# A change to a kernel

A Trainium2 kernel in raw Bass. Each change is traced through the code before it is run; then its result is given, and at the end why.

## The inputs

From the reference program:

~~~python
kernel_name = 'mk_gnn_resnorm_d2_gnn_r8_0d7f06'
~~~

The reference program's inputs, by name, type and shape:

~~~text
x: float32 [12500, 128]
src: int32 [212500]
dst: int32 [212500]
edge_attr_128: float32 [212500, 128]
L0_gnn_WQ: float32 [128, 128]
L0_gnn_WK: float32 [128, 128]
L0_gnn_WV: float32 [128, 128]
L0_gnn_WE: float32 [128, 128]
L0_gnn_bn_gamma: float32 [128]
L0_gnn_bn_beta: float32 [128]
L1_gnn_W: float32 [128, 128]
L1_gnn_att_src: float32 [128]
L1_gnn_att_dst: float32 [128]
L1_gnn_bias_gat: float32 [128]
L1_gnn_W1: float32 [128, 128]
L1_gnn_b1: float32 [128]
L1_gnn_g1: float32 [128]
L1_gnn_be1: float32 [128]
L1_gnn_W2: float32 [128, 128]
L1_gnn_b2: float32 [128]
L1_gnn_g2: float32 [128]
L1_gnn_be2: float32 [128]
~~~

## The kernel

This version passes the check below. Parts that the changes do not touch are left out, as marked.

~~~python
from contextlib import ExitStack
import concourse.bass as bass
from concourse import mybir
F32 = mybir.dt.float32
I32 = mybir.dt.int32
ALU = mybir.AluOpType
ACT = mybir.ActivationFunctionType
AX = mybir.AxisListType.X
P = 128
D = 128
H = 8
DH = D // H
N = 12500
E = 212500
G = 512
NG = -(-N // G)
NP = NG * G
T = G // P
CE = 512
K = CE // P
U, V = 4, 8
NC = -(-(-(-E // CE)) // V) * V
CR = 104
CJ = NC // CR
W = 64
SG = N // NG
ROW1 = 132
LAST = E - (NC - 1) * CE
# ... lines 29 to 34 left out
LEAD = 2
# ... lines 36 to 38 left out
SLOPE = 0.2
# ... lines 40 to 44 left out
    def __init__(self, eng, sem, start=0):
        self.eng, self.sem, self.start, self.n = eng, sem, start, 0
# ... lines 47 to 53 left out
    for sem in sems:
# ... lines 55 to 71 left out
def over_chunks(eng, body, last, slots):
    turns = last // slots - 1
# ... lines 74 to 76 left out
    for c in range(turns * slots, last):
# ... lines 78 to 92 left out
def window_base(nc, eng, m, c, j):
    base = eng.value_load(m["base_row"][0:1, bass.ds(c, 1)], min_val=0, max_val=N - 1)
    return nc.s_assert_within(base + j * W, 0, N - 1, skip_runtime_bounds_check_because="j*64 is at most the chunk's "
                              "largest destination less base[c]")
def at(i, n):
    return bass.ds(i * n, n)
# ... lines 99 to 105 left out
def build(nc, x, src, dst_rows, dst_cols, edges, weights, vectors, out):
    with ExitStack() as ctx:
        def sb(name, shape, dt=F32):
            return ctx.enter_context(nc.sbuf_tensor(name, shape, dt))
# ... lines 110 to 117 left out
        m["den_rows"] = dram("den_rows", [H, NP])
        m["inv_rows"] = dram("inv_rows", [H, NP])
# ... lines 120 to 128 left out
        m["ident"] = sb("ident", [P, P])
        m["iota"] = sb("iota", [P, W])
# ... lines 131 to 143 left out
def prologue(nc, m, dst_rows, dst_cols, weights, vectors):
    with ExitStack() as ctx:
        sem = lambda name: counted(nc, ctx, m, name)
        sb = lambda name, shape, dt=F32: ctx.enter_context(nc.sbuf_tensor(name, shape, dt))
# ... lines 148 to 150 left out
        rows = m["acc"][0:CR, 0, 0:CJ * CE].rearrange("p (j e) -> p j e", e=CE)
        low = m["acc"][0:CR, 1, 0:CJ * CE].rearrange("p (j e) -> p j e", e=CE)
        rows_i = m["acc"][0:CR, 2, 0:CJ * CE].bitcast(I32).rearrange("p (j e) -> p j e", e=CE)
        cols_i = m["acc"][:, 0, CJ * CE:CJ * CE + NC * K].bitcast(I32).rearrange("p (c k) -> p c k", k=K)
# ... lines 155 to 163 left out
        def _(sp):
# ... lines 165 to 170 left out
            sp.dma_start(m["base_row"][0:1, 0:NC], m["base_table"].unsqueeze(0)).then_inc(base_back, 16)
            sp.dma_start(m["base_row"][FAR_ROW:FAR_ROW + 1, 0:NC], m["far_table"].unsqueeze(0)).then_inc(base_back, 16)
# ... lines 173 to 180 left out
        def _(pool):
            nc.gpsimd.memset(m["ident"][:], 0.0).then_inc(ident_zero, 1)
            pool.wait_ge(ident_zero, 1)
            nc.gpsimd.affine_select(out=m["ident"][:], in_=m["ident"][:], compare_op=ALU.not_equal, fill=1.0,
                                    base=0, pattern=[[-1, P]], channel_multiplier=1).then_inc(made, 1)
            nc.gpsimd.iota(m["iota"][:], pattern=[[1, W]], base=0, channel_multiplier=0,
                           allow_small_or_imprecise_dtypes=True).then_inc(made, 1)
            nc.gpsimd.iota(m["shifts"][:], pattern=[[W, SHIFTS]], base=0, channel_multiplier=0,
# ... lines 189 to 192 left out
        def _(dve):
# ... lines 194 to 196 left out
            do(nc.vector.tensor_scalar(low, rows, 0.0, FAR, ALU.is_lt, ALU.mult))
# ... lines 198 to 207 left out
            do(nc.vector.tensor_tensor(m["dst_local"][:], m["dst_local"][:],
                                       base_all[:].unsqueeze(2).to_broadcast([P, NC, K]), ALU.subtract))
# ... lines 210 to 213 left out
def project(nc, m, x):
    with ExitStack() as ctx:
        sem = lambda name: counted(nc, ctx, m, name)
        sb = lambda name, shape, dt=F32: ctx.enter_context(nc.sbuf_tensor(name, shape, dt))
        ps = lambda name, shape: ctx.enter_context(nc.psum_tensor(name, shape, F32))
        x_in = [sem(f"x_in{s}") for s in range(4)]
        stored = [sem(f"qkv_stored{s}") for s in range(2)]
        turned, copied, kept = sem("x_turned"), sem("xt_copied"), sem("xt_kept")
        projected, q_out, kv_out = sem("projected"), sem("q_out"), sem("kv_out")
        xn = sb("xn", [P, 4, T, D])
        xt = sb("xt", [P, 2, G])
        q = sb("q", [P, 2, T, D])
        kv = sb("kv", [P, 2, T, 2 * D])
        ps_xt = ps("ps_xt", [P, 2, G])
        ps_qkv = ps("ps_qkv", [P, T, G])
        xg = x.rearrange("(g k p) d -> g p k d", k=T, p=P)
# ... lines 230 to 234 left out
        def _(sp):
            lead(sp, [*stored], DMA_LEAD)
            for s in range(4):
                sp.dma_start(xn[:, s], xg[s]).then_inc(x_in[s], 16)
            def body(g, s):
                if exists(g + 4):
                    sp.wait_ge(turned, g + 1)
                    sp.dma_start(xn[:, s], row(xg, g + 4)).then_inc(x_in[s], 16)
# ... lines 243 to 250 left out
        def _(pe):
            lead(pe, [projected], LEAD)
            def turn_x(g, s):
# ... lines 254 to 256 left out
                for k in range(T):
                    mm = nc.tensor.transpose(ps_xt[:, s % 2, at(k, P)], xn[:, s, k], m["ident"][:])
                mm.then_inc(turned, 1)
            turn_x(0, 0)
            def body(g, s):
                if exists(g + 1):
                    turn_x(g + 1, (s + 1) % 4)
                pe.wait_ge(copied, g + 1)
                for half in range(2):
                    pe.wait_ge(kv_out, g * 2 + half + LEAD - 1)
                    pe.wait_ge(q_out, g * 2 + half + LEAD - 1)
                    for k in (2 * half, 2 * half + 1):
                        mm = nc.tensor.matmul(ps_qkv[:, k, 0:3 * D], xt[:, s % 2, at(k, P)], wqkv, start=True, stop=True)
                    mm.then_inc(projected, 1)
            over_groups_ahead(pe, body, 4)
        @block.scalar
        def _(act):
            lead(act, [q_out], LEAD)
            def copy_x(g, s):
# ... lines 276 to 278 left out
                nc.scalar.activation(xt[:, s], ps_xt[:, s], ACT.Identity).then_inc(copied, 1)
            copy_x(0, 0)
            def body(g, s):
# ... lines 282 to 284 left out
                for half in range(2):
                    tiles = slice(2 * half, 2 * half + 2)
                    act.wait_ge(projected, g * 2 + half + 1 + LEAD)
                    nc.scalar.activation(q[:, s, tiles], ps_qkv[:, tiles, 0:D], ACT.Identity,
                                         scale=DH ** -0.5).then_inc(q_out, 1)
            over_groups_ahead(act, body)
        @block.vector
        def _(dve):
            lead(dve, [kept, kv_out], LEAD)
            def body(g, s):
                dve.wait_ge(copied, g + 1)
                nc.vector.tensor_copy(m["acc"][:, 2, at(g, G)], ps_xt[:, s]).then_inc(kept, 1)
# ... lines 297 to 302 left out
def edges0(nc, m, src, edges):
    with ExitStack() as ctx:
        sem = lambda name: counted(nc, ctx, m, name)
        sb = lambda name, shape, dt=F32: ctx.enter_context(nc.sbuf_tensor(name, shape, dt))
        ps = lambda name, shape: ctx.enter_context(nc.psum_tensor(name, shape, F32))
        src_in = [sem(f"src_in{i}") for i in range(V)]
        edge_in = [sem(f"edge_in{u}") for u in range(U)]
        kv_in = m["rows_in"][0:U]
# ... lines 311 to 317 stand in the diff
        kv = sb("kv_g", [P, U, K, 2 * D])
        hot = sb("hot", [P, U, K, W])
        hott = sb("hott", [W, 2, CE])
# ... lines 321 to 330 stand in the diff
        @block.sync
        def _(sp):
            def load_src(c, i):
                sp.dma_start(idx[:, i], row(src_c, c)).then_inc(src_in[i], 16)
            def load_edges(c, u):
                sp.dma_start(eat[:, u], edges[bass.ds(c, 1)].rearrange("a d e -> d (a e)")).then_inc(edge_in[u], 16)
            def load_window(c, u):
# ... lines 338 to 365 left out
            def body(c, i, peeled):
                pool.wait_ge(summed, c + 1 + LEAD)
                gather(c + U, (i + U) % V)
            over_chunks(pool, body, NC - U, V)
        @block.tensor
        def _(pe):
# ... lines 372 to 381 stand in the diff
                pe.wait_ge(edge_in[u], landed(c, u, 32, U))
                if not first:
                    pe.wait_ge(gated, c - 1 + LEAD)
                for k in range(K):
                    nc.tensor.matmul(ps_eh[:, b, k], eat[:, u, at(k, P)], m["w"][:, WE], start=True, stop=True)
                pe.wait_ge(copied, c + 1 + LEAD)
                for k in range(K):
                    mm = nc.tensor.matmul(ps_q[:, b, k], hott[:, b, at(k, P)], qw[:, u], start=True, stop=True)
# ... lines 390 to 395 stand in the diff
                for k in range(K):
                    mm = nc.tensor.matmul(ps_sum[:, b, W:2 * W], pex[:, b, k], hot[:, u, k],
                                          start=(k == 0), stop=(k == K - 1))
                mm.then_inc(summed, 1)
            turn(0, 0)
            turn(1, 1)
# ... lines 402 to 408 left out
            over_chunks(pe, body, NC, U)
        @block.scalar
        def _(act):
            lead(act, [copied], LEAD)
            def copy_out(c, u, first=False):
                b = u % 2
# ... lines 415 to 428 stand in the diff
            def body(c, u, peeled):
                if not (peeled and c + 2 >= NC):
                    copy_out(c + 2, (u + 2) % U)
                if not (peeled and c + 1 >= NC):
                    weigh(c + 1, (u + 1) % U)
            over_chunks(act, body, NC, U)
        @block.vector
        def _(dve):
            lead(dve, [gated, added], LEAD)
            def one_hot(c, u):
# ... lines 439 to 445 stand in the diff
                flat = lambda v: v.rearrange("p k d -> p (k d)")
                dve.wait_ge(spread, c + 1 + LEAD)
                dve.wait_ge(kv_in[u], landed(c, u, 16 * K, U))
                nc.vector.tensor_tensor(prod[:].rearrange("p (k d) -> p k d", d=D), ps_q[:, b],
                                        kv[:, u, :, 0:D], ALU.mult).then_inc(mult, 1)
                dve.wait_ge(mult, c * 2 + 1)
                nc.vector.tensor_tensor(prod[:], prod[:], flat(ps_eh[:, b]), ALU.mult).then_inc(gated, 1)
                dve.wait_ge(gated, c + 1 + LEAD)
                nc.vector.tensor_reduce(score[:, b], prod[:].rearrange("p (h d) -> p h d", d=DH), AX,
                                        ALU.add).then_inc(mult, 1)
                dve.wait_ge(mult, c * 2 + 2)
                nc.vector.tensor_scalar(score[:, b], score[:, b], CLIP, -CLIP, ALU.min, ALU.max).then_inc(scored, 1)
            def value(c, u):
# ... lines 459 to 465 stand in the diff
                window = acc[:, 0:2, bass.ds(base, W)]
                dve.wait_ge(summed, c + 1 + LEAD)
                dve.wait_ge(added, c + LEAD)
                nc.vector.tensor_tensor(window, window, ps_sum[:, b, 0:2 * W].rearrange("p (a w) -> p a w", w=W),
# ... lines 470 to 476 stand in the diff
            attend(0, 0)
            value(0, 0)
            def body(c, u, peeled):
                if not (peeled and c + 3 >= NC):
                    one_hot(c + 3, (u + 3) % U)
                if not (peeled and c + 1 >= NC):
# ... lines 483 to 487 left out
def far_windows0(nc, m, src, edges):
    with ExitStack() as ctx:
        sem = lambda name: counted(nc, ctx, m, name)
        sb = lambda name, shape, dt=F32: ctx.enter_context(nc.sbuf_tensor(name, shape, dt))
        ps = lambda name, shape: ctx.enter_context(nc.psum_tensor(name, shape, F32))
        src_in, edge_in, kv_in = sem("far0_src_in"), sem("far0_edge_in"), sem("far0_kv_in")
        hot_ready, turned, copied = sem("far0_hot_ready"), sem("far0_turned"), sem("far0_copied")
        spread, scored, weighed = sem("far0_spread"), sem("far0_scored"), sem("far0_weighed")
        valued, summed, added, step = sem("far0_valued"), sem("far0_summed"), sem("far0_added"), sem("far0_step")
        idx = sb("far0_idx", [P, K], I32)
        eat = sb("far0_eat", [P, CE])
# ... lines 499 to 501 left out
        hot = sb("far0_hot", [P, K, W])
        hott = sb("far0_hott", [W, CE])
        prod, score, pex = sb("far0_prod", [P, K, D]), sb("far0_score", [P, K * H]), sb("far0_pex", [P, K, D])
        ps_hott = ps("far0_ps_hott", [P, CE])
        ps_eh, ps_q, ps_sum = ps("far0_ps_eh", [P, K, D]), ps("far0_ps_q", [P, K, D]), ps("far0_ps_sum", [P, CE])
# ... lines 507 to 528 left out
        def _(pe):
            def body(c, j, visit):
# ... lines 531 to 533 left out
                for k in range(K):
                    mm = nc.tensor.transpose(ps_hott[0:W, at(k, P)], hot[:, k], m["ident"][:])
                mm.then_inc(turned, 1)
                pe.wait_ge(copied, visit)
                alone(pe, m["passed"])
                for k in range(K):
                    nc.tensor.matmul(ps_q[:, k], hott[:, at(k, P)], qw[:], start=True, stop=True)
                for k in range(K):
                    mm = nc.tensor.matmul(ps_eh[:, k], eat[:, at(k, P)], m["w"][:, WE], start=True, stop=True)
                mm.then_inc(spread, 1)
                pe.wait_ge(valued, visit)
                alone(pe, m["passed"])
                for k in range(K):
                    nc.tensor.matmul(ps_sum[:, 0:W], kv[:, k, D:2 * D], hot[:, k], start=(k == 0), stop=(k == K - 1))
                for k in range(K):
                    mm = nc.tensor.matmul(ps_sum[:, W:2 * W], pex[:, k], hot[:, k], start=(k == 0), stop=(k == K - 1))
                mm.then_inc(summed, 1)
            over_far_windows(pe, m, body)
        @block.scalar
        def _(act):
            def body(c, j, visit):
                act.wait_ge(turned, visit)
                nc.scalar.copy(hott[:], ps_hott[0:W, :]).then_inc(copied, 1)
                act.wait_ge(scored, visit)
                nc.scalar.activation(pex[:].rearrange("p k (h d) -> p (k h) d", d=DH),
                                     score[:].unsqueeze(2).to_broadcast([P, K * H, DH]), ACT.Exp).then_inc(weighed, 1)
            over_far_windows(act, m, body)
        @block.vector
        def _(dve):
            dve.sem_inc(step, 4)
            def body(c, j, visit):
                do = Steps(dve, step, visit * 4).ordered
                do(nc.vector.tensor_tensor(nodes[:], m["iota"][:], m["shifts"][:, bass.ds(j, 1)].to_broadcast([P, W]),
                                           ALU.add))
                nc.vector.tensor_tensor(hot[:], m["dst_local"][:, bass.ds(c, 1), :].rearrange("p a k -> p (a k)")
                                        .unsqueeze(2).to_broadcast([P, K, W]),
                                        nodes[:].unsqueeze(1).to_broadcast([P, K, W]),
# ... lines 571 to 573 left out
                do(nc.vector.tensor_tensor(prod[:], ps_q[:], kv[:, :, 0:D], ALU.mult))
                do(nc.vector.tensor_tensor(prod[:], prod[:], ps_eh[:], ALU.mult))
                do(nc.vector.tensor_reduce(score[:], prod[:].rearrange("p k (h d) -> p (k h) d", d=DH), AX, ALU.add))
                nc.vector.tensor_scalar(score[:], score[:], CLIP, -CLIP, ALU.min, ALU.max).then_inc(scored, 1)
                dve.wait_ge(weighed, visit)
                values = kv[:, :, D:2 * D]
                nc.vector.tensor_tensor(values, values, pex[:], ALU.mult).then_inc(valued, 1)
# ... lines 581 to 583 left out
                nc.vector.tensor_tensor(window, window, ps_sum[:, 0:2 * W].rearrange("p (a w) -> p a w", w=W),
# ... lines 585 to 587 left out
def batch_norm_scale(nc, do, mv, rstd, scale, shift, gamma, beta):
    do(nc.vector.tensor_tensor(scale, rstd, gamma, ALU.mult))
    do(nc.vector.tensor_tensor(shift, mv[:, 0:1], scale, ALU.mult))
    return nc.vector.tensor_tensor(shift, beta, shift, ALU.subtract)
def moments(nc, do, hold, y, stats, mv):
    for k in range(T):
        last = nc.vector.bn_stats(stats[:, k], y[:, k])
    do(last)
    hold()
    for k in range(T):
        last = nc.vector.bn_aggr(mv[:, k], stats[:, k])
    do(last)
# ... lines 600 to 602 left out
def nodes0(nc, m):
    with ExitStack() as ctx:
        sem = lambda name: counted(nc, ctx, m, name)
        sb = lambda name, shape, dt=F32: ctx.enter_context(nc.sbuf_tensor(name, shape, dt))
        ps = lambda name, shape: ctx.enter_context(nc.psum_tensor(name, shape, F32))
# ... lines 608 to 629 left out
        hn = sb("hn", [P, 2, G])
        y = sb("y", [P, 2, G])
# ... lines 632 to 634 left out
        x1t = sb("x1t", [P, 2, G])
        xl = sb("xl", [P, 2, T, ROW1])
        ad = sb("ad", [1, 2, G])
        logit = sb("logit", [P, G])
        ps_y = ps("ps_y", [P, 2, T, D])
        ps_x1t = ps("ps_x1t", [P, G])
        ps_xl = ps("ps_xl", [P, T, 2 * D])
        ps_xlt = ps("ps_xlt", [P, G])
        ps_logit = ps("ps_logit", [P, G])
        ps_ad = ps("ps_ad", [P, G])
        table = m["xl_table"].rearrange("(g k p) d -> g p k d", k=T, p=P)
        block = ctx.enter_context(nc.Block())
        den = sb("den0", [P, H * NP // P])
        def inverse_back(eng, heads):
            for piece, (first, end) in enumerate(PIECES):
                for h in heads:
                    eng.dma_start(acc[h * DH:(h + 1) * DH, 1, first * G:end * G],
                                  m["inv_rows"][h, first * G:end * G].partition_broadcast(DH)).then_inc(inv_in[piece], 16)
        @block.sync
        def _(sp):
            sp.dma_start(m["den_rows"], acc[0:P:DH, 1, :]).then_inc(den_out, 16)
            sp.wait_ge(den_out, 16)
            sp.dma_start(den[:], m["den_rows"].rearrange("h (a n) -> (h a) n", a=P // H)).then_inc(den_in, 16)
            sp.wait_ge(inverted, 1)
            sp.dma_start(m["inv_rows"].rearrange("h (a n) -> (h a) n", a=P // H), den[:]).then_inc(inv_out, 16)
            sp.wait_ge(inv_out, 16)
            inverse_back(sp, range(0, H, 2))
            lead(sp, [*x1t_out, *row_out], DMA_LEAD)
            def body(g, s):
                sp.wait_ge(x1t_ready, g + 1)
                sp.dma_start(m["x1t_table"][:, at(g, G)], x1t[:, s]).then_inc(x1t_out[s], 16)
                sp.wait_ge(row_ready, g + 1 + LEAD)
                sp.dma_start(row(table, g), xl[:, s]).then_inc(row_out[s], 16)
                sp.dma_start(m["ad_row"][at(g, G)].unsqueeze(0), ad[:, s]).then_inc(row_out[s], 16)
# ... lines 669 to 673 left out
        def _(pool):
            with pool.Fori(0, NG) as g:
                pool.wait_ge(divided, g + 1)
                nc.gpsimd.tensor_tensor(acc[:, 0, at(g, G)], acc[:, 0, at(g, G)], acc[:, 2, at(g, G)],
# ... lines 678 to 687 left out
        def _(pe):
            lead(pe, [x1_turned], LEAD)
            nc.tensor.transpose(ps_x1t[:, 0:D], w[:, W1G], m["ident"][:]).then_inc(wt_turned, 1)
# ... lines 691 to 693 left out
            def turn_y(g, s):
# ... lines 695 to 697 left out
                for k in range(T):
                    mm = nc.tensor.transpose(ps_y[:, s, k], y[:, s, at(k, P)], m["ident"][:])
                mm.then_inc(y_turned, 1)
            def turn_x1(g):
                pe.wait_ge(x1_ready, g + 1)
                for k in range(T):
                    mm = nc.tensor.transpose(ps_x1t[:, at(k, P)], x1[:, k], m["ident"][:])
                mm.then_inc(x1_turned, 1)
            def multiply(g, s):
# ... lines 707 to 711 left out
                for k in range(T):
                    nc.tensor.matmul(ps_xl[:, k, 0:ROW1], x1t[:, s, at(k, P)], waug[:], start=True, stop=True)
# ... lines 714 to 725 left out
        def _(act):
            lead(act, [row_ready], LEAD)
            act.wait_ge(inv_out, 16)
            inverse_back(act, range(1, H, 2))
            act.wait_ge(wt_turned, 1)
            nc.scalar.copy(w1gt[:], ps_x1t[:, 0:D]).then_inc(wt_copied, 1)
            act.wait_ge(scale_ready, 1)
            def batch_norm(g, s):
                if not (isinstance(g, int) and g < 2):
                    act.wait_ge(y_ready, g - 1 + LEAD)
                nc.scalar.activation(hn[:, s], acc[:, 0, at(g, G)], ACT.Identity, bias=shift[:], scale=scale[:]).then_inc(hn_ready, 1)
            def layer_norm(g, s):
                act.wait_ge(ln_ready, g + 1)
                act.wait_ge(x1_turned, g + LEAD)
                for k in range(T):
                    last = nc.scalar.activation(x1[:, k], ps_y[:, s, k], ACT.Identity, bias=lsh[:, s, k:k + 1],
                                                scale=lsc[:, s, k:k + 1])
                last.then_inc(x1_ready, 1)
            def keep_x1t(g, s):
                act.wait_ge(x1_turned, g + 1 + LEAD)
                act.wait_ge(x1t_out[s], before(g, s, 16, 2) + DMA_LEAD)
                nc.scalar.copy(x1t[:, s], ps_x1t[:]).then_inc(x1t_ready, 1)
            def rows_out(g, s):
                act.wait_ge(rows_made, g + 1)
                act.wait_ge(row_out[s], before(g, s, 32, 2) + DMA_LEAD)
                nc.scalar.copy(xl[:, s], ps_xl[:, :, 0:ROW1])
                nc.scalar.copy(ad[:, s], ps_ad[0:1, :]).then_inc(row_ready, 1)
# ... lines 753 to 764 left out
        def _(dve):
# ... lines 766 to 768 left out
            def divide(g):
                part = acc[:, 0, at(g, G)]
                nc.vector.tensor_tensor(part, part, acc[:, 1, at(g, G)], ALU.mult).then_inc(divided, 1)
            def slice_stats(g):
                dve.wait_ge(h_ready, g + 1)
                nc.vector.bn_stats(stats[:, bass.ds(g, 1)].rearrange("p a s -> p (a s)"),
                                   acc[:, 0, at(g, SG)]).then_inc(counted_slices, 1)
            for piece, (first, end) in enumerate(PIECES):
                dve.wait_ge(inv_in[piece], 16 * H)
# ... lines 778 to 795 left out
            do(nc.vector.tensor_tensor(wa_both[:], wa[:, 0:1].to_broadcast([P, P]), wa[:, 1:2].to_broadcast([P, P]), ALU.add))
            nc.vector.tensor_copy(logit[:, 0:1], wa[:, 0:1]).then_inc(wa_ready, 1)
            def add_x(g, s):
                dve.wait_ge(hn_ready, g + 1)
                nc.vector.tensor_tensor(y[:, s], hn[:, s], acc[:, 2, at(g, G)], ALU.add).then_inc(y_ready, 1)
# ... lines 801 to 803 left out
            def statistics(g, s):
                dve.wait_ge(ln_dev, g + 1)
                nc.vector.tensor_copy(lsc[:, s], lrs[:])
                nc.vector.scalar_tensor_tensor(lsh[:, s], lmv[:, :, 0], -1.0, lrs[:], ALU.mult,
                                               ALU.mult).then_inc(ln_ready, 1)
            def take(g):
# ... lines 810 to 812 left out
                nc.vector.tensor_copy(acc[:, 0, at(g, G)], ps_xlt[:]).then_inc(taken, 1)
                nc.vector.tensor_copy(logit[:], ps_logit[:]).then_inc(taken, 1)
                dve.wait_ge(taken, 2 * g + 2 + LEAD)
                nc.vector.scalar_tensor_tensor(acc[:, 2, at(g, G)], logit[:], SLOPE, logit[:], ALU.mult, ALU.max).then_inc(kept, 1)
# ... lines 817 to 832 left out
def edges1(nc, m, src):
    with ExitStack() as ctx:
        sem = lambda name: ctx.enter_context(nc.semaphore(name))
        sb = lambda name, shape, dt=F32: ctx.enter_context(nc.sbuf_tensor(name, shape, dt))
        ps = lambda name, shape: ctx.enter_context(nc.psum_tensor(name, shape, F32))
# ... lines 838 to 841 left out
        summed_logit, leaky, off_ready, masked = sem("summed_logit"), sem("leaky"), sem("off_ready"), sem("masked")
        largest, turned, column = sem("largest"), sem("max_turned"), sem("max_column")
        spread, max_step, shifted = sem("max_spread"), sem("max_step"), sem("shifted")
        weighed, summed, rescaled, added, set_up = sem("weighed1"), sem("summed1"), sem("rescaled"), sem("added1"), sem("set_up")
        max_written, slots_summed = sem("max_written"), sem("slots_summed")
        idx = sb("idx1", [P, V, K], I32)
# ... lines 848 to 865 stand in the diff
        @block.sync
        def _(sp):
            def load_src(c, u):
                sp.dma_start(idx[:, u], row(src_c, c)).then_inc(src_in[u], 16)
            def load_window(c, u):
                base = sp.value_load(m["base_row"][0:1, bass.ds(c, 1)], min_val=0, max_val=N - 1)
                sp.dma_start(adw[:, u], m["ad_row"][bass.ds(base, W)].partition_broadcast(P)).then_inc(ad_in[u], 16)
# ... lines 873 to 885 left out
        def _(pool):
            def gather(c, u):
                pool.wait_ge(src_in[u], landed(c, u, 16, V))
                alone(pool, m["passed"])
                for k in range(K):
                    nc.gpsimd.indirect_dma_start(
                        out=xg[:, u, k], out_offset=None, in_=m["xl_table"],
# ... lines 893 to 900 left out
        def _(pe):
            lead(pe, [summed], LEAD)
            def turn_top(c, u):
                pe.wait_ge(largest, c + 1)
                alone(pe, m["passed"])
                nc.tensor.transpose(ps_top[0:W, u % 2, 0:P], top[:, u % 2], m["ident"][:]).then_inc(turned, 1)
            def spread_max(c, u):
                pe.wait_ge(column, c + 1)
                nc.tensor.matmul(ps_max[:, u % 2, 0:W], col[:, u % 2:u % 2 + 1].to_broadcast([W, P]),
                                 m["ident"][0:W, 0:W], start=True, stop=True).then_inc(spread, 1)
            def sum_up(c, u):
                b = u % 2
                pe.wait_ge(slots_summed, c + 1)
                for k in range(K):
                    nc.tensor.matmul(ps_sum[:, b, 0:W], xg[:, u, k, 0:D], pw[:, b, k], start=(k == 0), stop=(k == K - 1))
                nc.tensor.matmul(ps_sum[:, b, W:2 * W], ones[:], pws[:, b], start=True, stop=True).then_inc(summed, 1)
# ... lines 917 to 930 left out
        def _(act):
            lead(act, [weighed], LEAD)
            def weigh(c, u, first=False):
# ... lines 934 to 938 left out
                nc.scalar.copy(acc[:, 2, bass.ds(base, W)], newm[:, b]).then_inc(max_written, 1)
                nc.scalar.activation(fade[:, u % 4], drop[:, b], ACT.Exp)
                nc.scalar.activation(pw[:, b], lg[:, u % 4], ACT.Exp).then_inc(weighed, 1)
            def logits(c, u, first=False):
                if not first:
                    act.wait_ge(weighed, c - 3 + LEAD)
# ... lines 945 to 951 stand in the diff
            weigh(0, 0, True)
            weigh(1, 1, True)
            logits(4, 4)
            def body(c, u, peeled):
                if not (peeled and c + 2 >= NC):
                    weigh(c + 2, (u + 2) % V)
                if not (peeled and c + 5 >= NC):
                    logits(c + 5, (u + 5) % V)
            over_chunks(act, body, NC, V)
# ... lines 961 to 974 stand in the diff
                dve.wait_ge(off_ready, c + 1)
                dve.wait_ge(leaky, c + 1)
                nc.vector.scalar_tensor_tensor(t, off[:], MASKED, t, ALU.mult, ALU.add).then_inc(masked, 1)
            def find_top(c, u):
                dve.wait_ge(masked, c + 1)
                nc.vector.tensor_reduce(top[:, u % 2], lg[:, u % 4].rearrange("p k w -> p w k"), AX,
                                        ALU.max).then_inc(largest, 1)
            def max_column(c, u):
                b = u % 2
                dve.wait_ge(turned, c + 1)
                nc.vector.tensor_reduce(col[:, b:b + 1], ps_top[0:W, b, 0:P], AX, ALU.max).then_inc(column, 1)
            def new_max(c, u, first=False):
# ... lines 987 to 992 left out
                nc.vector.tensor_tensor(newm[:, b], running, ps_max[:, b, 0:W], ALU.max).then_inc(max_step, 1)
                return running
            def shift(c, u, running):
# ... lines 996 to 998 left out
                nc.vector.tensor_tensor(lg[:, u % 4], lg[:, u % 4], newm[:, b].unsqueeze(1).to_broadcast([P, K, W]),
                                        ALU.subtract).then_inc(shifted, 1)
            def sum_slots(c, u):
                dve.wait_ge(weighed, c + 1 + LEAD)
                nc.vector.tensor_reduce(pws[:, u % 2], pw[:, u % 2].rearrange("p k w -> p w k"), AX,
                                        ALU.add).then_inc(slots_summed, 1)
            def rescale(c, u):
                base = dve.value_load(m["base_row"][0:1, bass.ds(c, 1)], min_val=0, max_val=N - 1)
                window = acc[:, 0:2, bass.ds(base, W)]
                dve.wait_ge(weighed, c + 1 + LEAD)
                nc.vector.tensor_tensor(window, window, fade[:, u % 4].unsqueeze(1).to_broadcast([P, 2, W]),
                                        ALU.mult).then_inc(rescaled, 1)
                return window
            def add_up(c, u, window):
                dve.wait_ge(rescaled, c + 1)
                dve.wait_ge(summed, c + 1 + LEAD)
                nc.vector.tensor_tensor(window, window, ps_sum[:, u % 2, 0:2 * W].rearrange("p (a w) -> p a w", w=W),
# ... lines 1016 to 1049 left out
def far_windows1(nc, m, src):
    with ExitStack() as ctx:
        sem = lambda name: ctx.enter_context(nc.semaphore(name))
        sb = lambda name, shape, dt=F32: ctx.enter_context(nc.sbuf_tensor(name, shape, dt))
        ps = lambda name, shape: ctx.enter_context(nc.psum_tensor(name, shape, F32))
# ... lines 1055 to 1058 left out
        weighed, summed, added, step = sem("far1_weighed"), sem("far1_summed"), sem("far1_added"), sem("far1_step")
        idx = sb("far1_idx", [P, K], I32)
        adw = sb("far1_adw", [P, W])
        xg = sb("far1_xg", [P, K, ROW1])
        nodes = sb("far1_nodes", [P, W])
        ones = sb("far1_ones", [P, P])
        lg, off, pw = sb("far1_lg", [P, K, W]), sb("far1_off", [P, K, W]), sb("far1_pw", [P, K, W])
        top, newm, drop, fade = (sb(f"far1_{n}", [P, W]) for n in ("top", "newm", "drop", "fade"))
        col = sb("far1_col", [W, 1])
        ps_top, ps_max, ps_sum = ps("far1_ps_top", [P, G]), ps("far1_ps_max", [P, G]), ps("far1_ps_sum", [P, CE])
# ... lines 1069 to 1072 left out
        def _(sp):
            def body(c, j, visit):
                sp.dma_start(idx[:], row(src_c, c)).then_inc(src_in, 16)
                base = window_base(nc, sp, m, c, j)
                sp.dma_start(adw[:], m["ad_row"][bass.ds(base, W)].partition_broadcast(P)).then_inc(ad_in, 16)
# ... lines 1078 to 1080 left out
        def _(pool):
            def body(c, j, visit):
                pool.wait_ge(src_in, visit * 16)
                alone(pool, m["passed"])
                for k in range(K):
                    nc.gpsimd.indirect_dma_start(
                        out=xg[:, k], out_offset=None, in_=m["xl_table"],
# ... lines 1088 to 1090 left out
        def _(pe):
            pe.wait_ge(ones_set, 1)
            def body(c, j, visit):
                pe.wait_ge(largest, visit)
                alone(pe, m["passed"])
                nc.tensor.transpose(ps_top[0:W, 0:P], top[:], m["ident"][:]).then_inc(turned, 1)
                pe.wait_ge(column, visit)
                nc.tensor.matmul(ps_max[:, 0:W], col[:].to_broadcast([W, P]), m["ident"][0:W, 0:W],
                                 start=True, stop=True).then_inc(spread, 1)
                pe.wait_ge(weighed, visit)
                for k in range(K):
                    nc.tensor.matmul(ps_sum[:, 0:W], xg[:, k, 0:D], pw[:, k], start=(k == 0), stop=(k == K - 1))
                for k in range(K):
                    mm = nc.tensor.matmul(ps_sum[:, W:2 * W], ones[:], pw[:, k], start=(k == 0), stop=(k == K - 1))
                mm.then_inc(summed, 1)
            over_far_windows(pe, m, body)
        @block.scalar
        def _(act):
            def body(c, j, visit):
                act.wait_ge(ad_in, visit * 16)
                act.wait_ge(xl_in, visit * (16 * K))
                for k in range(K):
                    last = nc.scalar.activation(lg[:, k], adw[:], ACT.Identity, bias=xg[:, k, D:D + 1])
                last.then_inc(summed_logit, 1)
                base = window_base(nc, act, m, c, j)
                act.wait_ge(shifted, visit)
                nc.scalar.activation(fade[:], drop[:], ACT.Exp)
                nc.scalar.copy(acc[:, 2, bass.ds(base, W)], newm[:])
                nc.scalar.activation(pw[:], lg[:], ACT.Exp).then_inc(weighed, 1)
            over_far_windows(act, m, body)
        @block.vector
        def _(dve):
            nc.vector.memset(ones[:], 1.0).then_inc(ones_set, 1)
            dve.sem_inc(step, 6)
            def body(c, j, visit):
                do = Steps(dve, step, visit * 6).ordered
                do(nc.vector.tensor_tensor(nodes[:], m["iota"][:], m["shifts"][:, bass.ds(j, 1)].to_broadcast([P, W]),
                                           ALU.add))
                do(nc.vector.tensor_tensor(off[:], m["dst_local"][:, bass.ds(c, 1), :].rearrange("p a k -> p (a k)")
                                           .unsqueeze(2).to_broadcast([P, K, W]),
                                           nodes[:].unsqueeze(1).to_broadcast([P, K, W]), ALU.not_equal))
                dve.wait_ge(summed_logit, visit)
                do(nc.vector.scalar_tensor_tensor(lg[:], lg[:], SLOPE, lg[:], ALU.mult, ALU.max))
                do(nc.vector.scalar_tensor_tensor(lg[:], off[:], MASKED, lg[:], ALU.mult, ALU.add))
                nc.vector.tensor_reduce(top[:], lg[:].rearrange("p k w -> p w k"), AX, ALU.max).then_inc(largest, 1)
                dve.wait_ge(turned, visit)
                nc.vector.tensor_reduce(col[:], ps_top[0:W, 0:P], AX, ALU.max).then_inc(column, 1)
# ... lines 1138 to 1140 left out
                do(nc.vector.tensor_tensor(newm[:], running, ps_max[:, 0:W], ALU.max))
                nc.vector.tensor_tensor(drop[:], running, newm[:], ALU.subtract)
                nc.vector.tensor_tensor(lg[:], lg[:], newm[:].unsqueeze(1).to_broadcast([P, K, W]),
                                        ALU.subtract).then_inc(shifted, 1)
                window = acc[:, 0:2, bass.ds(base, W)]
                dve.wait_ge(weighed, visit)
                do(nc.vector.tensor_tensor(window, window, fade[:].unsqueeze(1).to_broadcast([P, 2, W]), ALU.mult))
                dve.wait_ge(summed, visit)
                nc.vector.tensor_tensor(window, window, ps_sum[:, 0:2 * W].rearrange("p (a w) -> p a w", w=W),
# ... lines 1150 to 1152 left out
def nodes1(nc, m, out):
    with ExitStack() as ctx:
        sem = lambda name: ctx.enter_context(nc.semaphore(name))
        sb = lambda name, shape, dt=F32: ctx.enter_context(nc.sbuf_tensor(name, shape, dt))
        ps = lambda name, shape: ctx.enter_context(nc.psum_tensor(name, shape, F32))
# ... lines 1158 to 1173 left out
        bias = sb("bias_both", [P, 1])
        r = sb("r", [P, 2, G])
        x1t = sb("x1t_b", [P, 2, G])
        y = sb("y_b", [P, 2, G])
# ... lines 1178 to 1185 left out
        ps_lin = ps("ps_lin", [P, 2, 512])
        ps_y = ps("ps_y1", [P, 2, T, D])
# ... lines 1188 to 1190 left out
        def _(sp):
            lead(sp, [*out_stored], DMA_LEAD)
            sp.dma_start(m["den_row1"].unsqueeze(0), acc[0:1, 1, :]).then_inc(den_out, 16)
# ... lines 1194 to 1198 left out
            for piece, (first, end) in enumerate(PIECES):
                sp.dma_start(acc[:, 1, first * G:end * G],
                             m["inv_row1"][first * G:end * G].partition_broadcast(P)).then_inc(inv_in[piece], 16)
            def load(g, s):
                sp.dma_start(x1t[:, s], m["x1t_table"][:, at(g, G)]).then_inc(x1_in[s], 16)
# ... lines 1204 to 1227 left out
        def _(pe):
# ... lines 1229 to 1240 left out
            def turn_y(g, s):
# ... lines 1242 to 1244 left out
                for k in range(T):
                    mm = nc.tensor.transpose(ps_y[:, s, k], y[:, s, at(k, P)], m["ident"][:])
                mm.then_inc(y_turned, 1)
            over_groups_ahead(pe, turn_y)
        @block.scalar
        def _(act):
            lead(act, [lin_out[0], normed], LEAD)
            act.wait_ge(bias_ready, 1)
            def bias_out(g, s):
                act.wait_ge(lin[0], g + 1 + LEAD)
                nc.scalar.activation(acc[:, 0, at(g, SG)], ps_lin[:, s, 0:SG], ACT.Identity,
                                     bias=bias[:]).then_inc(lin_out[0], 1)
            over_groups(act, bias_out)
            act.wait_ge(scaled[0], 1)
            def hidden(g, s):
                if not (isinstance(g, int) and g < 2):
                    act.wait_ge(lin[1], g - 1 + LEAD)
                nc.scalar.activation(r[:, s, 0:SG], acc[:, 0, at(g, SG)], ACT.Relu, bias=shift[:, 0:1],
# ... lines 1263 to 1270 left out
            def normalise(g, s):
                act.wait_ge(ln_ready, g + 1)
                act.wait_ge(out_stored[s], before(g, s, 16, 2) + DMA_LEAD)
                for k in range(T):
                    last = nc.scalar.activation(xo[:, s, k], ps_y[:, s, k], ACT.Identity, bias=lsh[:, s, k:k + 1],
                                                scale=lsc[:, s, k:k + 1])
                last.then_inc(normed, 1)
# ... lines 1278 to 1285 left out
        def _(dve):
            lead(dve, [y_ready, lin_out[1]], LEAD)
            dve.wait_ge(bias_made, 1)
            nc.vector.tensor_tensor(bias[:], ps_y[:, 0, 0, 0:1], vec[:, B1:B1 + 1], ALU.add).then_inc(bias_ready, 1)
# ... lines 1290 to 1293 left out
            def divide(g, s):
                if not (isinstance(g, int) and g < 4):
                    dve.wait_ge(lin[0], g - 3 + LEAD)
                nc.vector.tensor_tensor(quot[:, s], acc[:, 0, at(g, SG)], acc[:, 1, at(g, SG)],
                                        ALU.mult).then_inc(divided, 1)
            def slice_stats(layer, g):
                dve.wait_ge(lin_out[layer], g + 1 + LEAD)
                nc.vector.bn_stats(stats[:, bass.ds(g, 1)].rearrange("p a s -> p (a s)"),
                                   acc[:, layer, at(g, SG)]).then_inc(stat[layer], 1)
# ... lines 1303 to 1334 left out
            def add_x1(g, s):
                dve.wait_ge(h_ready, g + 1)
                dve.wait_ge(x1_in[s], landed(g, s, 16, 2))
                nc.vector.scalar_tensor_tensor(y[:, s], x1t[:, s], 2.0, r[:, s], ALU.mult, ALU.add).then_inc(y_ready, 1)
# ... lines 1339 to 1342 left out
            def statistics(g, s):
                dve.wait_ge(ln_dev, g + 1)
                nc.vector.tensor_copy(lsc[:, s], lrs[:])
                nc.vector.scalar_tensor_tensor(lsh[:, s], lmv[:, :, 0], -1.0, lrs[:], ALU.mult,
                                               ALU.mult).then_inc(ln_ready, 1)
# ... lines 1348 to 1383 left out
~~~

## The check

Each version is built for the chip and then run in the instruction-level simulator with its race detector on. The run must end, and the outputs must be finite and agree with the reference within bounds. A version can fail by a data race, a semaphore race, a deadlock, NaN or inf, wrong values, a read of memory that it has not written, or a refusal by the build. The simulator fills memory that was never written with NaN and refuses most reads of bytes that still belong to an earlier tile.

## Change 1, to the kernel above

~~~diff
--- before.py
+++ after.py
@@ -311,7 +311,7 @@
         hot_ready, turned, copied = sem("hot_ready"), sem("hot_turned"), sem("hot_copied")
         spread, gated, scored = sem("spread"), sem("gated"), sem("scored")
         weighed, valued, summed, added = sem("weighed"), sem("valued"), sem("summed"), sem("added")
-        mult, clear = sem("mult"), sem("cleared")
+        mult, clear, shared = sem("mult"), sem("cleared"), sem("shared")
         idx = sb("idx", [P, V, K], I32)
         eat = sb("eat", [P, U, CE])
         qw = sb("qw", [W, U, D])
@@ -321,10 +321,12 @@
         prod = sb("prod", [P, CE])
         score = sb("score", [P, 2, K * H])
         pex = sb("pex", [P, 2, K, D])
-        ps_hott = ps("ps_hott", [P, 2, CE])
+        ps_hott = ps("ps_hott", [P, CE])
+        ps_pex = ps("ps_pex", [P, 2, K, D])
         ps_eh = ps("ps_eh", [P, 2, K, D])
         ps_q = ps("ps_q", [P, 2, K, D])
-        ps_sum = ps("ps_sum", [P, 2, CE])
+        ps_sums = ps("ps_sums", [P, 4, 2 * W])
+        ps_sum, ps_iota = ps_sums[:, 0:2], ps_sums[:, 2, 0:W]
         src_c = src.rearrange("(c p k) -> c p k", p=P, k=K)
         block = ctx.enter_context(nc.Block())
         acc = m["acc"]
@@ -372,10 +374,10 @@
             lead(pe, [spread, summed], LEAD)
             def turn(c, u):
                 pe.wait_ge(hot_ready, c + 1)
-                pe.wait_ge(copied, c - 1 + LEAD)
+                pe.wait_ge(copied, c + LEAD)
                 alone(pe, m["passed"])
                 for k in range(K):
-                    mm = nc.tensor.transpose(ps_hott[0:W, u % 2, at(k, P)], hot[:, u, k], m["ident"][:])
+                    mm = nc.tensor.transpose(ps_hott[0:W, at(k, P)], hot[:, u, k], m["ident"][:])
                 mm.then_inc(turned, 1)
             def spread_out(c, u, first=False):
                 b = u % 2
@@ -390,6 +392,7 @@
                 mm.then_inc(spread, 1)
             def sum_up(c, u):
                 b = u % 2
+                pe.wait_ge(shared, c + 1)
                 pe.wait_ge(valued, c + 1)
                 for k in range(K):
                     nc.tensor.matmul(ps_sum[:, b, 0:W], kv[:, u, k, D:2 * D], hot[:, u, k], start=(k == 0), stop=(k == K - 1))
@@ -415,14 +418,16 @@
                 act.wait_ge(turned, c + 1)
                 if not first:
                     act.wait_ge(spread, c - 1 + LEAD)
-                nc.scalar.copy(hott[:, b], ps_hott[0:W, b]).then_inc(copied, 1)
+                nc.scalar.copy(hott[:, b], ps_hott[0:W, :]).then_inc(copied, 1)
             def weigh(c, u, first=False):
                 b = u % 2
                 act.wait_ge(scored, c + 1)
                 if not first:
                     act.wait_ge(summed, c - 1 + LEAD)
+                nc.scalar.activation(ps_pex[:, b].rearrange("p k (h d) -> p (k h) d", d=DH),
+                                     score[:, b].unsqueeze(2).to_broadcast([P, K * H, DH]), ACT.Exp).then_inc(weighed, 1)
                 nc.scalar.activation(pex[:, b].rearrange("p k (h d) -> p (k h) d", d=DH),
-                                     score[:, b].unsqueeze(2).to_broadcast([P, K * H, DH]), ACT.Exp).then_inc(weighed, 1)
+                                     score[:, b].unsqueeze(2).to_broadcast([P, K * H, DH]), ACT.Exp).then_inc(shared, 1)
             copy_out(0, 0, True)
             copy_out(1, 1, True)
             weigh(0, 0, True)
@@ -439,7 +444,7 @@
                 nc.vector.tensor_tensor(hot[:, u],
                                         m["dst_local"][:, bass.ds(c, 1), :].rearrange("p a k -> p (a k)")
                                         .unsqueeze(2).to_broadcast([P, K, W]),
-                                        m["iota"][:].unsqueeze(1).to_broadcast([P, K, W]),
+                                        ps_iota.unsqueeze(1).to_broadcast([P, K, W]),
                                         ALU.is_equal).then_inc(hot_ready, 1)
             def attend(c, u):
                 b = u % 2
@@ -459,7 +464,7 @@
                 b = u % 2
                 dve.wait_ge(weighed, c + 1)
                 values = kv[:, u, :, D:2 * D]
-                nc.vector.tensor_tensor(values, values, pex[:, b], ALU.mult).then_inc(valued, 1)
+                nc.vector.tensor_tensor(values, values, ps_pex[:, b], ALU.mult).then_inc(valued, 1)
             def add_up(c, u):
                 b = u % 2
                 base = dve.value_load(m["base_row"][0:1, bass.ds(c, 1)], min_val=0, max_val=N - 1)
@@ -470,7 +475,8 @@
                                         ALU.add).then_inc(added, 1)
             nc.vector.memset(acc[:, 0], 0.0).then_inc(clear, 1)
             nc.vector.memset(acc[:, 1], ATTN_EPS).then_inc(clear, 1)
-            dve.wait_ge(clear, 2)
+            nc.vector.tensor_copy(ps_iota, m["iota"][:]).then_inc(clear, 1)
+            dve.wait_ge(clear, 3)
             one_hot(0, 0)
             one_hot(1, 1)
             one_hot(2, 2)
@@ -848,18 +854,20 @@
         adw = sb("adw", [P, V, W])
         xg = sb("xg", [P, V, K, ROW1])
         ones = sb("ones", [P, P])
-        lg = sb("lg", [P, 4, K, W])
+        raw = sb("raw", [P, 4, K, W])
         off = sb("off", [P, K, W])
         top = sb("top", [P, 2, W])
         col = sb("col", [W, 2])
         newm = sb("newm", [P, 2, W])
         drop = sb("drop", [P, 2, W])
-        fade = sb("fade", [P, 4, W])
         pw = sb("pw", [P, 2, K, W])
         pws = sb("pws", [P, 2, W])
-        ps_top = ps("ps_top", [P, 2, G])
-        ps_max = ps("ps_max", [P, 2, G])
-        ps_sum = ps("ps_sum1", [P, 2, CE])
+        ps_lg = ps("ps_lg", [P, 4, G])
+        lg, fade = ps_lg[:, :, 0:K * W].rearrange("p b (k w) -> p b k w", w=W), ps_lg[:, :, K * W:(K + 1) * W]
+        ps_tops = ps("ps_tops", [P, 2, G])
+        ps_top, ps_max = ps_tops[:, :, 0:P], ps_tops[:, :, P:P + W]
+        ps_sums = ps("ps_sum1", [P, 2, CE])
+        ps_sum, ps_iota = ps_sums[:, :, 0:2 * W], ps_sums[:, 0, 2 * W:3 * W]
         src_c = src.rearrange("(c p k) -> c p k", p=P, k=K)
         block = ctx.enter_context(nc.Block())
         acc = m["acc"]
@@ -945,7 +953,7 @@
                 act.wait_ge(ad_in[u], landed(c, u, 16, V))
                 act.wait_ge(xl_in[u], landed(c, u, 16 * K, V) + past[u])
                 for k in range(K):
-                    last = nc.scalar.activation(lg[:, u % 4, k], adw[:, u], ACT.Identity, bias=xg[:, u, k, D:D + 1])
+                    last = nc.scalar.activation(raw[:, u % 4, k], adw[:, u], ACT.Identity, bias=xg[:, u, k, D:D + 1])
                 last.then_inc(summed_logit, 1)
             for c in range(4):
                 logits(c, c, True)
@@ -961,14 +969,15 @@
         @block.vector
         def _(dve):
             nc.vector.memset(ones[:], 1.0).then_inc(set_up, 1)
-            dve.wait_ge(set_up, 1)
+            nc.vector.tensor_copy(ps_iota, m["iota"][:]).then_inc(set_up, 1)
+            dve.wait_ge(set_up, 2)
             def find_off(c, u):
-                t = lg[:, u % 4]
+                t = raw[:, u % 4]
                 dve.wait_ge(summed_logit, c + 1)
-                nc.vector.scalar_tensor_tensor(t, t, SLOPE, t, ALU.mult, ALU.max).then_inc(leaky, 1)
+                nc.vector.scalar_tensor_tensor(lg[:, u % 4], t, SLOPE, t, ALU.mult, ALU.max).then_inc(leaky, 1)
                 nc.vector.tensor_tensor(off[:], m["dst_local"][:, bass.ds(c, 1), :].rearrange("p a k -> p (a k)")
                                         .unsqueeze(2).to_broadcast([P, K, W]),
-                                        m["iota"][:].unsqueeze(1).to_broadcast([P, K, W]),
+                                        ps_iota.unsqueeze(1).to_broadcast([P, K, W]),
                                         ALU.not_equal).then_inc(off_ready, 1)
             def mask(c, u):
                 t = lg[:, u % 4]
~~~

### Trace

1. The hunks, in order.
- 311: adds semaphore `shared` in `edges0`.
- 321: `ps_hott` becomes [P, CE]; new `ps_pex` [P, 2, K, D]; `ps_sums` [P, 4, 2W], with `ps_sum` = slots 0 and 1, `ps_iota` = slot 2, columns 0:W.
- 372: `turn` waits `copied >= c + LEAD` and writes the single `ps_hott`.
- 390: `sum_up` waits `shared >= c + 1`.
- 415: `copy_out` reads the single `ps_hott`; `weigh` runs Exp twice, into `ps_pex` (`weighed`) and `pex` (`shared`).
- 439: `one_hot` reads `ps_iota`.
- 459: `value` reads `ps_pex[:, b]`.
- 470: DVE copies `iota` into `ps_iota`; `clear` wait goes to 3.
- 848: `edges1`: SBUF `raw`; `lg` and `fade` move to `ps_lg`; `ps_top` and `ps_max` share `ps_tops`; `ps_iota` sits in `ps_sum1` slot 0.
- 945: `logits` writes `raw`.
- 961: `ps_iota` copy, `set_up` wait 2; `find_off` reads `raw`, writes `lg`, reads `ps_iota`.

2. Does PSUM fit? K = 4, D = 128, W = 64; a bank holds 512 fp32.
`edges0`: `ps_hott` 2048 B, `ps_pex` 4096, `ps_eh` 4096, `ps_q` 4096, `ps_sums` 4 × 128 × 4 = 2048. Total 16384 B, exactly 8 banks. `edges1`: `ps_lg` 8192, `ps_tops` 4096, `ps_sum1` 4096, also 16384 B. All sizes are whole banks, so both fit.

3. Are the new operands legal? `value`: `values` in SBUF, `ps_pex` in PSUM, one PSUM input. `one_hot` and `find_off`: `dst_local` SBUF, `ps_iota` PSUM, one each. The leaky step reads `t` twice, which is why `t` is SBUF `raw`; only the output is PSUM. `mask`: `off` SBUF, `t` PSUM. `shift`: `lg` PSUM, `newm` SBUF. `rescale`: `window` SBUF, `fade` PSUM. All PSUM writes are fp32. No matmul reads PSUM: PE still takes `pex`, `pw`, `pws`, `top`, `col` from SBUF. No illegal operand among the printed lines.

4. First writers. `ps_iota` is written by `tensor_copy` and closed by `dve.wait_ge(clear, 3)` and `dve.wait_ge(set_up, 2)` before the first read. `ps_pex[:, b]` is written by `weigh(c)` before `value(c)` through `weighed >= c + 1`. `lg` is written by `find_off`, and `mask` waits on `leaky`. Matmuls with `start=True` in the same bank clear bits only, so the iota data stay.

5. Single `ps_hott`: is the overwrite ordered? `copied` starts at LEAD = 2; `copy_out(c)` brings it to c + 3. `turn(0)` needs 2, met at once. `turn(1)` needs 3, i.e. `copy_out(0)` done; that copy needs only `turned >= 1`. `turn(c)` follows `copy_out(c-1)`, which is the reader of the bank. `copy_out(c)` follows `turn(c)` by `turned`. For deadlock: `copy_out(c+1)` needs `turn(c+1)` and `spread >= c + 2`, that is `spread_out(c-1)`, both earlier PE work than `turn(c+2)` in the natural order. The PE loop body, lines 402 to 408, is left out. No cycle shows in print.

6. `ps_pex` reuse. `weigh(c)` waits `summed >= c + 1`, which with lead 2 means `sum_up(c-2)` done; that waited `valued >= c - 1`, so `value(c-2)` had finished reading the same slot. Each slot is its own bank. `weigh(c+1)` writes the other bank while `value(c)` reads. The second Exp writes SBUF `pex`, guarded to PE by `shared >= c + 1`. Closed.

7. The bank of `ps_sums` in `edges0`. Slot 0 is bytes 0 to 511, slot 1 bytes 512 to 1023, `ps_iota` bytes 1024 to 1279, all of one bank and all 128 partitions. Before the change each slot of `ps_sum` was 512 fp32, a bank to itself. The Trainium skill, "PSUM — Partial Sum Buffer", states that two engines on the same bank and quadrant at once collide even at disjoint columns, a TensorE write against a VectorE read included, and that guards must go by bank.

PE writes this bank in `sum_up(c)`, released by `shared >= c + 1` and `valued >= c + 1`. DVE reads it in `one_hot` (`ps_iota`) and `add_up` (`ps_sum[:, b]`).

First trip: DVE runs `one_hot(0..2)`, `attend(0, 0)`, `value(0, 0)`, which makes `valued` 1. The body for c = 0 begins `one_hot(c + 3, (u + 3) % U)`, i.e. `one_hot(3, 3)`, reading `ps_iota`. PE meanwhile holds `valued >= 1` and, after the second Exp, `shared >= 1`, and starts the eight matmuls of `sum_up(0)` into slot 0. Does PE wait for `one_hot(3)` first? The only printed wait on `hot_ready` is in `turn(c)`, `hot_ready >= c + 1`; ordering would need `turn(3)` ahead of `sum_up(0)`. The prologue holds `turn(0)` and `turn(1)`, and the rest of the PE order is left out. Does DVE wait for `sum_up(0)` first? The diff shows no added wait in `one_hot`, and the one printed DVE wait on `summed` is in `add_up(0)`, later in the body. No printed line orders the pair.

8. The same bank, a second pair. `add_up(c)` reads slot b after `summed >= c + 3`. `sum_up(c+1)` writes slot 1 − b once `value(c+1)` is done. If `value(c+1)` precedes `add_up(c)` on DVE, PE writes while DVE reads; the DVE order is in lines 483 to 487, left out. Middle trip c = 200: `value(200)` is issued in body 199, and body 200 opens with `one_hot(203)`, again beside `sum_up(200)`. With E/CE rounded up to 416 = NC, the last trips c ≥ 413 skip `one_hot`, so the conflict of step 7 stands on trips 0 to 412.

9. `edges1`, briefly. `ps_iota` shares bank 0 of `ps_sum1` with slot 0, which PE writes in `sum_up` for even c after `slots_summed >= c + 1`; `find_off` reads it with only `summed_logit` as a wait. `ps_top[:, b]` and `ps_max[:, b]` now share a bank: `turn_top(c+2)` waits on `largest` alone while `new_max(c)` may read `ps_max[:, b]`. In `ps_lg`, ACT writes `fade` and reads `lg` in bank u % 4, while DVE `rescale(c)` reads `fade` there and `find_off(c+4)` writes `lg`; the DVE pair shares an engine, and the order of the loops is left out. These are further candidates, met after `edges0`.

10. Weighing. Space and operands pass the build (steps 2, 3); no unwritten read, no printed deadlock (4 to 6). The packing of both `ps_sum` slots and `ps_iota` into one bank leaves the PE writes of `sum_up(c)` unordered against the DVE read in `one_hot(c+3)`, from the first trip of `edges0`. Byte ranges are disjoint, so the fault is a bank conflict rather than a byte overlap; values alone would come out right. The forecast is a data race by PSUM bank conflict on `ps_sums`, with the `edges1` banks behind it.

Verdict before the run: it fails with a data race (chance of passing: 17 in 100).

### Result

The version failed with a data race.

~~~text
PsumBankConflict: PSUM bank conflict (core 0): PE WRITE(ps_sums) and the earlier DVE READ(ps_sums) both use PSUM bank 7, partitions 0-31, and nothing orders them: the earlier instruction is DVE instruction #101 and engine PE is only synchronized with DVE instructions through #100.
Prior Instruction I-1946 : DVE TensorTensor out=[dt.float32@hot_set+768:[[1024, 128], [1, 256]]] in=[dt.float32@dst_local_set:R[DVE_tmp_1955][[1664, 128], [1, 4], [0, 64]], dt.float32@ps_sums_set+256:[[512, 128], [0, 4], [1, 64]]] op=AluOpType.is_equal  update:S[hot_ready]++1
Current Instruction I-1653 :  PE Matmult wait:S[valued]>=R[PE_tmp_1649] out=[dt.float32@ps_sums_set:[[512, 128], [1, 64]]] in=[dt.float32@hot_set:[[1024, 128], [1, 64]], dt.float32@kv_g_set+128:[[4096, 128], [1, 128]]] start_tensor_calc=True stop_tensor_calc=False tile_size=(128, 128) tile_position=(0, 0) 
~~~

## Trying a fix

Step 7: DVE #101 is `one_hot(3)`, `hot` offset 768, reading `ps_iota`; the PE matmul is `sum_up(0)`, bank 7. `one_hot` can wait on `summed`; `sum_up` on `added` for step 8. Step 9 likely needs `ps_iota` moved to `ps_lg` and `turn_top` held for `shifted`.

~~~diff
--- before.py
+++ after.py
@@ -394,4 +394,5 @@
                 b = u % 2
                 pe.wait_ge(shared, c + 1)
+                pe.wait_ge(added, c + LEAD)
                 pe.wait_ge(valued, c + 1)
                 for k in range(K):
@@ -485,4 +486,5 @@
             def body(c, u, peeled):
                 if not (peeled and c + 3 >= NC):
+                    dve.wait_ge(summed, c + 1 + LEAD)
                     one_hot(c + 3, (u + 3) % U)
                 if not (peeled and c + 1 >= NC):
@@ -868,5 +870,5 @@
         ps_top, ps_max = ps_tops[:, :, 0:P], ps_tops[:, :, P:P + W]
         ps_sums = ps("ps_sum1", [P, 2, CE])
-        ps_sum, ps_iota = ps_sums[:, :, 0:2 * W], ps_sums[:, 0, 2 * W:3 * W]
+        ps_sum, ps_iota = ps_sums[:, :, 0:2 * W], ps_lg[:, :, (K + 1) * W:(K + 2) * W]
         src_c = src.rearrange("(c p k) -> c p k", p=P, k=K)
         block = ctx.enter_context(nc.Block())
@@ -911,4 +913,6 @@
             def turn_top(c, u):
                 pe.wait_ge(largest, c + 1)
+                if not (isinstance(c, int) and c < 2):
+                    pe.wait_ge(shifted, c - 1)
                 alone(pe, m["passed"])
                 nc.tensor.transpose(ps_top[0:W, u % 2, 0:P], top[:, u % 2], m["ident"][:]).then_inc(turned, 1)
@@ -970,5 +974,5 @@
         def _(dve):
             nc.vector.memset(ones[:], 1.0).then_inc(set_up, 1)
-            nc.vector.tensor_copy(ps_iota, m["iota"][:]).then_inc(set_up, 1)
+            nc.vector.tensor_copy(ps_iota, m["iota"][:].unsqueeze(1).to_broadcast([P, 4, W])).then_inc(set_up, 1)
             dve.wait_ge(set_up, 2)
             def find_off(c, u):
@@ -978,5 +982,5 @@
                 nc.vector.tensor_tensor(off[:], m["dst_local"][:, bass.ds(c, 1), :].rearrange("p a k -> p (a k)")
                                         .unsqueeze(2).to_broadcast([P, K, W]),
-                                        ps_iota.unsqueeze(1).to_broadcast([P, K, W]),
+                                        ps_iota[:, u % 4].unsqueeze(1).to_broadcast([P, K, W]),
                                         ALU.not_equal).then_inc(off_ready, 1)
             def mask(c, u):
~~~

`one_hot(c + 3)` now follows `sum_up(c)`, `value(c + 1)` releases the next sum only afterwards, and `added` orders each sum behind the previous `add_up`. In `edges1`, four iota copies use columns 320 to 383 of the existing `ps_lg` banks, so space is unchanged. The main risk is the left-out order of `edges1`: waiting for `shifted` could deadlock if `turn_top` runs too far ahead. A pass is more likely than not. Chance of passing: 70 in 100.

The patched version passed the check.

The run confirms that the patched orders satisfy the check; the version was not run on a chip. The `summed` wait cures the reported pair and gives up the overlap of `one_hot(c + 3)` with `sum_up(c)`. That `value(c + 1)` comes after `one_hot(c + 3)`, and so holds back `sum_up(c + 1)`, rests on the left-out lines of the DVE body. The `added` and `shifted` waits guess at left-out loops and may order more than needed; they and the `ps_iota` move were not tested alone. "is `one_hot(3)`" and "is `sum_up(0)`": the offsets prove only the slots, so the chunks are likely.

## Why change 1 failed

The deciding rule is in the message and in the Trainium skill, "PSUM — Partial Sum Buffer": two engines must not use one bank × quadrant unordered, even on disjoint columns. Before the change, `one_hot` read `m["iota"]` from SBUF.

On a chip (not run), the same page says an overlap raises `PSUM_COLLISION`, status 1004, and the reader mostly gets wrong data, here `hot`.

The trace in hindsight. Step 7 decided it; the message settles its doubt over the left-out PE order.

Step 10 is false for a chip in "values alone would come out right": the skill page says colliding readers mostly get wrong data.

Step 8 rested on left-out DVE lines. The patched version adds a wait on `added` there, so whether that pair raced is not shown.

Step 9 also rested on left-out loops. The patched version moves its `ps_iota` out of `ps_sum1` and holds `turn_top` for `shifted`; whether either pair raced is not shown. The sharing of `ps_lg` between ACT and DVE stays, with the iota copies added, and drew no report.

To carry over. When a read-only constant moves from SBUF into spare columns of a PSUM tensor, find every matmul that writes that bank, and every ScalarE access to it, in the same quadrants, and check that each is ordered against each VectorE read of the constant; disjoint columns give no protection.
